# A change to a kernel

A Trainium2 kernel in raw Bass. Each change is traced through the code before it is run; then its result is given, and at the end why.

## The inputs

From the reference program:

~~~python
kernel_name = 'mk_adaln_d2_jaxref_r8_752cd1'
~~~

The reference program's inputs, by name, type and shape:

~~~text
L0_attn_x: float32 [4, 256, 256]
L0_attn_Wq: float32 [256, 2048]
L0_attn_Wk: float32 [256, 2048]
L0_attn_Wv: float32 [256, 2048]
L0_attn_Wz: float32 [256, 2048]
L0_attn_Wa: float32 [256, 16]
L0_attn_Wb: float32 [256, 16]
L0_attn_conv_q_w: float32 [2048, 4]
L0_attn_conv_k_w: float32 [2048, 4]
L0_attn_conv_v_w: float32 [2048, 4]
L0_attn_norm_w: float32 [2048]
L0_attn_Wout: float32 [2048, 256]
L0_ffn_lut: float32 [16]
L0_ffn_gate_idx: int32 [688, 256]
L0_ffn_up_idx: int32 [688, 256]
L0_ffn_down_idx: int32 [256, 688]
L0_c: float32 [4, 256]
L0_wmod: float32 [256, 1536]
L1_attn_wq_codes: float32 [256, 2048]
L1_attn_wq_scales: float32 [8, 2048]
L1_attn_bq: float32 [2048]
L1_attn_wk_codes: float32 [256, 2048]
L1_attn_wk_scales: float32 [8, 2048]
L1_attn_bk: float32 [2048]
L1_attn_wv_codes: float32 [256, 2048]
L1_attn_wv_scales: float32 [8, 2048]
L1_attn_bv: float32 [2048]
L1_attn_wo_codes: float32 [2048, 256]
L1_attn_wo_scales: float32 [64, 256]
L1_attn_bo: float32 [256]
L1_ffn_norm_w: float32 [256]
L1_ffn_gate_w: float32 [32, 256]
L1_ffn_w13: float32 [32, 256, 256]
L1_ffn_w2: float32 [32, 128, 256]
L1_ffn_shared_gate_w: float32 [256, 128]
L1_ffn_shared_up_w: float32 [256, 128]
L1_ffn_shared_down_w: float32 [128, 256]
L1_c: float32 [4, 256]
L1_wmod: float32 [256, 1536]
~~~

## The kernel

This version passes the check below. Parts that the changes do not touch are left out, as marked.

~~~python
from contextlib import ExitStack
import concourse.bass as bass
from concourse import mybir
ALU = mybir.AluOpType
ACT = mybir.ActivationFunctionType
AX = mybir.AxisListType
F32 = mybir.dt.float32
F32R = mybir.dt.float32r
I32 = mybir.dt.int32
U32 = mybir.dt.uint32
P = 128
B, S, D = 4, 256, 256
T = B * S
KC = D // P
NT = T // P
H, HD, TAPS = 16, 128, 4
PAD = TAPS - 1
BAND = T + B * PAD
INTER, LUT = 688, 16
MT = -(-INTER // P)
# ... lines 21 to 28 stand in the diff
EW = 3 * D
SCALE = float(HD) ** -0.5
assert LW * H == LUTC and HD == P
# ... lines 32 to 34 left out
M_CW, M_NW, M_WBA, M_BQKV, M_BO, M_RMS, M_GW = 0, 192, 208, 272, 320, 322, 324
M_ALL = 324 + KC * E
def build(nc, a, out, b_rows, code_rows):
    ctx = ExitStack()
    named = {}
    def sg(name):
        if name not in named:
            named[name] = ctx.enter_context(nc.semaphore(name))
        return named[name]
    def norm(tag, step, k=KC - 1):
        order = [t for t in ("n0", "r0", "n1", "n2", "n3", "n4")
                 if t not in {"mean": "r0 n4", "centred": "r0 n4", "scaled": "r0 n4", "out": "r0 n4", "sq": "r0", "var": "r0", "rows": "r0", "rows_sb": "r0"}
# ... lines 47 to 50 left out
    def sb(name, cols, dt=F32):
        return ctx.enter_context(nc.sbuf_tensor(name, [P, cols], dt))[:, :]
# ... lines 53 to 56 left out
    with ctx:
        psum = ctx.enter_context(nc.psum_tensor("psum", [P, 8 * 512], F32))[:, :]
        def bank(i, n=512):
            return psum[:, i * 512:i * 512 + n]
# ... lines 61 to 66 stand in the diff
        iota_e, tok_id = cst[:, C_IOTA:C_IOTA + E], cst[:, C_TOK:C_TOK + NT]
        small = sb("small", 680)
        used = [0]
        def few(n):
            v = small[:, used[0]:used[0] + n]
            used[0] += n
            assert used[0] <= 640
            return v
        mod = [few(6 * KC * B), few(6 * KC * B)]
        msgn, mabs = few(6 * KC * B), few(6 * KC * B)
        stat, rstd, neg_half = few(NT), few(NT), few(2 * NT)
        ct = [few(KC * B), few(KC * B)]
        a_tok, a_head = few(H * NT), few(NT)
        ssq_s, rqk0, rqk1 = few(2 * NT), few(2 * NT), few(2 * NT)
# ... lines 81 to 89 stand in the diff
            o, v = base, []
            for n in sizes:
                v.append(of[:, o:o + n])
                o += n
            assert o <= ARENA, o
# ... lines 95 to 114 stand in the diff
        p0, p1 = carve(512, 512, base=10 * T)
        pt_h, pt_l = carve(4 * 512, 4 * 512, base=11 * T, of=arena_r)
        code, scl, w10, w11 = carve(QKV, QKV, QKV, QKV, base=15 * T)
        wqh0, wqh1, wql0, wql1 = carve(QK, QK, QK, QK, base=15 * T + 4 * QKV, of=arena_r)
        (wo_c,) = carve(H * D, base=15 * T + 4 * QKV + 4 * QK)
        (wo_s,) = carve(H * D, base=9 * T)
# ... lines 121 to 123 left out
        (xr, we0, we1, cb0, cb1, sg0, sg1, aa0, aa1, ov, code_t, oh, lg, ex, mk, eqs, pos, tot, m8, mi, mif) = carve(
            KC * T, EW, EW, T, T, T, T, T, T, T, T, NT * E, NT * E, NT * E, NT * E, NT * E, NT * E, NT * E,
            NT * 8, NT * 8, NT * 8, base=5 * T)
# ... lines 127 to 132 left out
        t_star = small[0:1, 640:640 + NE].bitcast(I32)
# ... lines 134 to 158 left out
        def var_pe(pe, tag):
            for k in range(KC):
                pe.wait_ge(*norm(tag, "sq", k))
                for t in range(NT):
                    i = nc.tensor.matmul(bank(2)[0:2 * NT, 0:P], select(t), ln_sq[:, k * T + t * P:k * T + t * P + P],
                                         start=(t == 0 and k == 0), stop=(t == NT - 1 and k == KC - 1))
            i.then_inc(norm(tag, "rows")[0], 1)
            pe.wait_ge(*norm(tag, "rows_sb"))
            nc.tensor.transpose(bank(3)[:, 0:2 * NT], ln_b[0:2 * NT, 0:P], ident[0:2 * NT, 0:2 * NT])\
                .then_inc(norm(tag, "var")[0], 1)
        def spread_pe(pe, tag):
            pe.wait_ge(*norm(tag, "diag"))
            for n in range(2):
                i = nc.tensor.matmul(bank(4 + n), ones, ln_b[:, n * 512:n * 512 + 512], start=True, stop=True)
            i.then_inc(norm(tag, "spread")[0], 1)
        def square_act(act, tag, src, ready):
            for k in range(KC):
                act.wait_ge(*norm(*ready, k))
                nc.scalar.activation(chunk(ln_sq, k), chunk(src, k), ACT.Square).then_inc(norm(tag, "sq")[0], 1)
        def centre_dve(dve, tag):
            dve.wait_ge(*norm(tag, "mean"))
            for k in range(KC):
                nc.vector.tensor_tensor(chunk(ln_c, k), chunk(x_t, k), psum[:, 0:T], ALU.subtract)\
                    .then_inc(norm(tag, "centred")[0], 1)
        def stat_dve(dve, tag, eps):
            dve.wait_ge(*norm(tag, "rows"))
            nc.vector.tensor_copy(ln_b[0:2 * NT, 0:P], bank(2)[0:2 * NT, 0:P]).then_inc(norm(tag, "rows_sb")[0], 1)
            dve.wait_ge(*norm(tag, "var"))
            nc.vector.tensor_scalar(stat, bank(3)[:, 0:NT], 1.0 / D, eps, ALU.mult, ALU.add).then_inc(norm(tag, "stat")[0], 1)
        def diag_dve(dve, tag):
            dve.wait_ge(*norm(tag, "rstd"))
            nc.vector.tensor_tensor(by_tile(ln_b), over_tiles(ident, NT), over_cols(rstd, P), ALU.mult)\
# ... lines 191 to 194 left out
        def modulate_dve(dve, tag, l, w_shift, w_scale):
            dve.wait_ge(*norm(tag, "spread"))
            for k in range(KC):
                nc.vector.tensor_tensor(chunk(ln_c, k), chunk(ln_c, k), psum[:, 4 * 512:4 * 512 + T], ALU.mult)\
                    .then_inc(norm(tag, "scaled")[0], 1)
            for k in range(KC):
                dve.wait_ge(*norm(tag, "scaled", k))
                for b in range(B):
                    c = slice(k * T + b * S, k * T + b * S + S)
                    i = nc.vector.tensor_scalar(h_t[:, c], ln_c[:, c], modv(l, w_scale, k, b), modv(l, w_shift, k, b),
                                                ALU.mult, ALU.add)
# ... lines 206 to 214 left out
            spread_pe(pe, tag)
        def residual_dve(dve, done, l, w, y, k):
            for b in range(B):
# ... lines 218 to 228 stand in the diff
            return psum[:, 4 * 512 + i * P:4 * 512 + i * P + P]
        def s_seam(b):
            return psum[:, 4 * 512 + T + b * PAD:4 * 512 + T + b * PAD + PAD]
        def turns0(eng, turn):
            turn(0, 0, 0, (1,))
            turn(1, 0, 1, (1, 2))
            with eng.Fori(1, H // 2) as i:
# ... lines 236 to 239 left out
        def turns1(eng, turn):
            turn(0, 0, 0, (1,))
            turn(1, 0, 1, (1, 2))
            with eng.Fori(1, H // 2) as i:
# ... lines 244 to 246 left out
        def since(h, n):
            return not isinstance(h, int) or h >= n
# ... lines 249 to 251 left out
        def _(sp):
            sp.dma_start(ct[0], a["c0"]).then_inc(sg("in_c"), 16)
            sp.dma_start(ct[1], a["c1"]).then_inc(sg("in_c"), 16)
            sp.dma_start(x_t, a["x"]).then_inc(sg("in_x"), 16)
            sp.dma_start(cst, a["cst"]).then_inc(sg("in_cst"), 16)
            sp.dma_start(wmod[0], a["wmod0"]).then_inc(sg("in_wmod0"), 16)
# ... lines 258 to 273 stand in the diff
                sp.dma_start(gate[:, 0:T], b_rows[bass.ds(h, 1), :].broadcast_to([P, T])).then_inc(sg("a0_b"), 16)
                for s in "qk":
                    if since(h, 1):
                        sp.wait_ge(sg("a0_rope_" + s), h)
                    sp.wait_ge(sg("a0_conv_" + s), 3 * h + 3)
                    sp.dma_start(sw[s][0:64, :], c_[s][64:128, :]).then_inc(sg("a0_sw_" + s), 16)
                    sp.dma_start(sw[s][64:128, :], c_[s][0:64, :]).then_inc(sg("a0_sw_" + s), 16)
# ... lines 281 to 291 stand in the diff
                turn(2 * i, i, 0, True)
                turn(2 * i + 1, i, 1, True)
# ... lines 294 to 305 stand in the diff
                for g in range(4):
                    sp.dma_start(scl[32 * g:32 * g + 32, :], a["qkv_scales"][h][g:g + 1, :].broadcast_to([32, QKV]))\
                        .then_inc(sg("a1_code"), 16)
            load1(0)
            sp.dma_start(wo_c, a["wo_codes"]).then_inc(sg("in_wo"), 16)
            for g in range(4):
                sp.dma_start(wo_s[32 * g:32 * g + 32, :], a["wo_scales"][g:g + 1, :].broadcast_to([32, H * D]))\
# ... lines 313 to 316 left out
            def load_up(e, par):
                sp.dma_start(we[par][:, 0:2 * D], a["w_moe"][e][:, 0:2 * D]).then_inc(sg(f"moe_w13_{par}"), 16)
            def load_down(e, par):
                sp.dma_start(we[par][:, 2 * D:EW], a["w_moe"][e][:, 2 * D:EW]).then_inc(sg(f"moe_w2_{par}"), 16)
            def load_code(e, par):
                sp.dma_start(code_b[par], code_rows[bass.ds(e, 1), :].broadcast_to([P, T])).then_inc(sg(f"moe_c{par}"), 16)
# ... lines 323 to 334 left out
            def load_e(e, par, ahead=True):
# ... lines 336 to 339 left out
                if ahead:
# ... lines 341 to 346 left out
            load_e(NE - 2, 1, ahead=False)
            load_e(NE - 1, 0, ahead=False)
# ... lines 349 to 353 left out
        def _(pe):
# ... lines 355 to 393 left out
            def turn(h, hh, par, st):
                def w(j, k):
                    return wh[par][:, (j * KC + k) * P:(j * KC + k) * P + P]
                if 1 in st:
                    pe.wait_ge(sg(f"a0_w{par}"), 16 * (hh + 1))
# ... lines 399 to 409 left out
                if 3 in st:
# ... lines 411 to 414 left out
                    t.then_inc(sg("a0_gT"), 1)
# ... lines 416 to 424 left out
                if 2 in st:
                    pe.wait_ge(sg("a0_rope_q"), h)
                    pe.wait_ge(sg("a0_rope_k"), h)
                    if since(h, 2):
                        pe.wait_ge(sg("a0_gT_sb"), h - 1)
# ... lines 430 to 449 left out
                if 1 in st:
                    for j, s in enumerate("qk"):
                        pe.wait_ge(sg("a0_sq_" + s), h + 1)
                        if since(h, 1) and j == 0:
# ... lines 454 to 474 left out
            pe.wait_ge(sg("a0_gT_sb"), H)
            pe.wait_ge(sg("a0_sqo"), H)
            def out_project(w, between=lambda: None):
                for m in range(KC):
                    for n in range(2):
                        for h in range(H):
                            i = nc.tensor.matmul(bank(2 * m + n), w[:, h * D + m * P:h * D + m * P + P],
                                                 G[:, h * T + n * 512:h * T + n * 512 + 512], start=(h == 0), stop=(h == H - 1))
                    i.then_inc(sg("attn_out"), 1)
                    if m == 0:
                        between()
# ... lines 486 to 495 stand in the diff
                for o in range(KC):
                    for n in range(2):
                        i = nc.tensor.matmul(bank(4 + 2 * o + n), lut_w[0:r, 2 * UPC + m * D + o * P:2 * UPC + m * D + o * P + P],
                                             hsb[m % 2][0:r, n * 512:n * 512 + 512], start=(m == 0), stop=(m == MT - 1))
                    i.then_inc(sg("f_down"), 1)
            for m in range(MT):
# ... lines 502 to 504 left out
                project(slot(0), lambda k: lut_w[:, k * INTER + m * P:k * INTER + m * P + r], r).then_inc(sg("f_g"), 1)
                if m:
                    pe.wait_ge(sg("f_h"), m)
                project(slot(1), lambda k: lut_w[:, UPC + k * INTER + m * P:UPC + k * INTER + m * P + r], r)\
# ... lines 509 to 514 left out
            def project_by_halves(dst, par, j):
                for n in range(2):
                    for k in range(KC):
                        w, c = slice((j * KC + k) * P, (j * KC + k) * P + P), slice(k * T + n * 512, k * T + n * 512 + 512)
# ... lines 519 to 521 left out
            def turn1(h, hh, par, st):
# ... lines 523 to 525 left out
                def scores(b):
                    if b < 2:
                        if since(h, 2):
# ... lines 529 to 531 left out
                    for i in range(2):
                        c = slice(b * S + i * P, b * S + i * P + P)
# ... lines 534 to 536 left out
                def turned(b):
                    pe.wait_ge(sg("a1_norm"), 4 * (h - 1) + b + 1)
                    if b >= 2 or since(h, 2):
# ... lines 540 to 604 left out
            def up_e(e, par):
                pe.wait_ge(sg("moe_w13_hi"), e + 1)
                pe.wait_ge(sg("moe_w13_lo"), e + 1)
                for j, (ready, done) in enumerate((("moe_silu", "moe_g"), ("moe_gu", "moe_u"))):
# ... lines 609 to 615 left out
                    i.then_inc(sg(done), 1)
# ... lines 617 to 658 left out
        def _(act):
# ... lines 660 to 664 left out
            nc.scalar.activation(ba_sb, psum[0:2 * H, 4 * 512:4 * 512 + T], ACT.Copy).then_inc(sg("ba_sb"), 1)
            def turn(h, hh, par, st):
                def cw(w, j):
                    return par_in[:, bass.ds(M_CW + (w * H + h) * TAPS + j, 1)]
                def silu_and_tap(w, s, dst):
# ... lines 670 to 678 left out
                    elif since(h, 1):
# ... lines 680 to 682 left out
                    nc.scalar.activation(by_batch(dst), by_batch(u[s])[:, :, 0:S], ACT.Copy, scale=cw(w, 0))\
                        .then_inc(sg("a0_tap_" + s), 1)
                if 1 in st:
                    if not since(h, 1):
# ... lines 687 to 689 left out
                if 3 in st:
                    act.wait_ge(sg("a0_gT"), h - 1)
                    nc.scalar.activation(G[:, bass.ds((h - 2) * T, T)], psum[:, 4 * 512:4 * 512 + T], ACT.Copy,
                                         scale=par_in[:, bass.ds(M_NW + h - 2, 1)]).then_inc(sg("a0_gT_sb"), 1)
                if 1 in st:
                    silu_and_tap(1, "k", ck)
                    silu_and_tap(2, "v", cv[par])
                    for s in "qk":
                        act.wait_ge(sg("a0_conv_" + s), 3 * h + 3)
                        if since(h, 1):
# ... lines 700 to 702 left out
                    if since(h, 2):
                        act.wait_ge(sg("a0_gT"), h - 1)
                    nc.scalar.activation(sz[par], slot(1), ACT.Silu).then_inc(sg("a0_silu_z"), 1)
                    act.wait_ge(sg("a0_ab"), h + 1)
                    nc.scalar.activation(gate, gate, ACT.Tanh, scale=0.5).then_inc(sg("a0_tanh"), 1)
                if 2 in st:
                    act.wait_ge(sg("a0_vT"), h)
                    if since(h, 2):
                        act.wait_ge(sg("a0_o"), h - 1)
                    act.wait_ge(sg("a0_rqk"), h)
                    for i in range(NT):
                        c = slice(i * P, i * P + P)
                        m = nc.scalar.activation(v_tok[:, c], slot(0)[:, c], ACT.Copy,
                                                 scale=rqk[1 - par][:, NT + i:NT + i + 1])
                    m.then_inc(sg("a0_v_tok"), 1)
                    act.wait_ge(sg("a0_o"), h)
                    if since(h, 2):
                        act.wait_ge(sg("a0_sqo"), h - 1)
                    for i in range(NT):
                        if i == NT // 2:
                            m.then_inc(sg("a0_sqo_lo"), 1)
                            act.wait_ge(sg("a0_g_hi"), h)
                        m = nc.scalar.activation(junk[:, i * P:i * P + P], slot(1)[:, i * P:i * P + P], ACT.Square, scale=rqk[1 - par][:, i:i + 1],
# ... lines 726 to 731 stand in the diff
            for m in range(MT):
                r = min(P, INTER - m * P)
                act.wait_ge(sg("f_g"), m + 1)
                if m:
                    act.wait_ge(sg("f_h"), m)
                nc.scalar.activation(gsb[0:r, :], slot(0)[0:r, :], ACT.Silu).then_inc(sg("f_silu"), 1)
            square_act(act, "n2", ln_c, ("n2", "centred"))
            def turn1(h, hh, par, st):
                old = 1 - par
                def expo(b):
# ... lines 742 to 745 left out
                    elif since(h, 2):
                        act.wait_ge(sg("a1_T"), n - 1)
                    for i in range(2):
                        e = nc.scalar.activation(prob[b % 2][:, i * S:i * S + S], bank(4 + b % 2)[:, i * S:i * S + S], ACT.Exp,
                                                 bias=nmax[:, 2 * b + i:2 * b + i + 1], scale=SCALE,
# ... lines 751 to 761 left out
                if 1 in st:
                    act.wait_ge(sg("a1_q"), h + 1)
                    nc.scalar.activation(q_h[par], slot(0), ACT.Identity, bias=par_in[:, bass.ds(M_BQKV + h, 1)])\
# ... lines 765 to 770 left out
                if 1 in st:
                    act.wait_ge(sg("a1_k"), h + 1)
                    nc.scalar.activation(k_h, slot(1), ACT.Identity, bias=par_in[:, bass.ds(M_BQKV + H + h, 1)])\
# ... lines 774 to 786 left out
            def upper_13(e, par, hh):
                act.wait_ge(sg(f"moe_w13_{par}"), 16 * (hh + 1))
                if since(e, 2):
                    act.wait_ge(sg("moe_u"), e - 1)
                nc.scalar.activation(eh[par][:, 0:2 * D], we[par][:, 0:2 * D], ACT.Copy).then_inc(sg("moe_w13_hi"), 1)
# ... lines 792 to 800 left out
            nc.scalar.activation(code_t[0:E, :], psum[0:E, 4 * 512:4 * 512 + T], ACT.Copy).then_inc(sg("moe_codeT"), 1)
            def expert(e, par, hh, ahead=True):
                act.wait_ge(sg("moe_g"), e + 1)
                if since(e, 2):
                    act.wait_ge(sg("moe_gu"), e - 1)
                nc.scalar.activation(sgl[par], slot(0), ACT.Silu).then_inc(sg("moe_silu"), 1)
                act.wait_ge(sg(f"moe_w2_{par}"), 16 * (hh + 1))
                if since(e, 2):
                    act.wait_ge(sg("moe_down"), e - 1)
                nc.scalar.activation(eh[par][:, 2 * D:EW], we[par][:, 2 * D:EW], ACT.Copy).then_inc(sg("moe_w2_hi"), 1)
                act.wait_ge(sg("moe_act"), 2 * (e + 1))
                nc.scalar.activation(aa_h[par], aa[par], ACT.Copy).then_inc(sg("moe_hi"), 1)
                if ahead:
                    upper_13(e + 2, par, hh + 1)
# ... lines 815 to 820 left out
            expert(NE - 2, 1, NE // 2 - 1, ahead=False)
            expert(NE - 1, 0, NE // 2, ahead=False)
        @block.vector
        def _(dve):
            def modulation(l):
                dve.wait_ge(sg("mod_ps"), l + 1)
                n = KC * B
                done = sg("mod")
                nc.vector.tensor_copy(mod[l], bank(6 + l)[:, 0:6 * n]).then_inc(done, 1)
                dve.wait_ge(done, 4 * l + 1)
                for w in (CA, CB):
                    nc.vector.tensor_scalar(mod[l][:, w * n:w * n + n], mod[l][:, w * n:w * n + n], 1.0, None, ALU.add)
                for w in (GA, GB):
                    g = slice(w * n, w * n + n)
                    nc.vector.tensor_scalar(msgn[:, g], mod[l][:, g], 0.0, 2.0, ALU.is_ge, ALU.mult)
                    i = nc.vector.tensor_scalar(mabs[:, g], mod[l][:, g], -1.0, 0.25, ALU.mult, ALU.max)
                i.then_inc(done, 1)
                dve.wait_ge(done, 4 * l + 2)
                for w in (GA, GB):
                    g = slice(w * n, w * n + n)
                    i = nc.vector.tensor_tensor(mabs[:, g], mabs[:, g], mod[l][:, g], ALU.max)
                i.then_inc(done, 1)
                dve.wait_ge(done, 4 * l + 3)
                for w in (GA, GB):
                    g = slice(w * n, w * n + n)
                    i = nc.vector.scalar_tensor_tensor(mod[l][:, g], msgn[:, g], -1.0, mabs[:, g], ALU.add, ALU.mult)
                i.then_inc(done, 1)
                dve.wait_ge(done, 4 * l + 4)
            dve.wait_ge(sg("in_x"), 16)
            dve.wait_ge(sg("in_cst"), 16)
            centre_dve(dve, "n0")
# ... lines 852 to 862 stand in the diff
            nc.vector.tensor_copy(a_tok.rearrange("p (h i) -> p h i", i=NT),
                                  bank(6)[:, 0:NT * 2 * H].rearrange("p (i c) -> p c i", c=2 * H)[:, H:2 * H, :])\
                .then_inc(sg("a_sb"), 1)
            dve.wait_ge(sg("in_par"), 16)
            def turn(h, hh, par, st):
                def conv(w, s, dst):
                    dve.wait_ge(sg("a0_tap_" + s), h + 1)
                    for j in range(1, TAPS):
                        if j > 1:
                            dve.wait_ge(sg("a0_conv_" + s), 3 * h + j - 1)
                        nc.vector.scalar_tensor_tensor(by_batch(dst), by_batch(u[s])[:, :, j:j + S],
                                                       par_in[:, bass.ds(M_CW + (w * H + h) * TAPS + j, 1)],
                                                       by_batch(dst), ALU.mult, ALU.add).then_inc(sg("a0_conv_" + s), 1)
# ... lines 876 to 890 stand in the diff
                    dve.wait_ge(sg("a0_tanh"), h)
                    nc.vector.scalar_tensor_tensor(by_tile(gm[:, 0:T]), by_tile(gate[:, 0:T]), 1.0, over_tiles(mask, NT),
                                                   ALU.add, ALU.mult)
                    nc.vector.scalar_tensor_tensor(seams(gm), seams(gate), 1.0, over_tiles(seam, B), ALU.add, ALU.mult)\
# ... lines 895 to 897 left out
                if 2 in st:
                    dve.wait_ge(sg("a0_ssqT"), h)
                    if since(h, 2):
# ... lines 901 to 907 stand in the diff
                    dve.wait_ge(sg("a0_gm"), h)
                    if since(h, 2):
                        dve.wait_ge(sg("a0_o"), h - 1)
                    nc.vector.tensor_tensor(A, psum[:, 4 * 512:4 * 512 + BAND], gm, ALU.mult).then_inc(sg("a0_A"), 1)
# ... lines 912 to 918 stand in the diff
                    nc.vector.tensor_copy(rows_sb[0:2 * NT, :], bank(7)[0:2 * NT, 0:P]).then_inc(sg("a0_rows_sb"), 1)
                if 2 in st:
                    dve.wait_ge(sg("a0_o"), h)
                    dve.wait_ge(sg("a0_silu_z"), h)
                    for n in range(NT):
# ... lines 924 to 927 left out
                        c = slice(i * P, i * P + P)
                        m = nc.vector.scalar_tensor_tensor(sz[1 - par][:, c], slot(1)[:, c], rqk[1 - par][:, i:i + 1],
                                                           sz[1 - par][:, c], ALU.mult, ALU.mult)
# ... lines 931 to 934 left out
            dve.wait_ge(sg("a0_sqo"), H)
            nc.vector.tensor_reduce(stat, ss_all.rearrange("p (h i) -> p i h", i=NT), AX.X, ALU.add).then_inc(sg("rms_sum"), 1)
# ... lines 937 to 951 stand in the diff
                    dve.wait_ge(sg("rms_sb"), 1)
                nc.vector.tensor_tensor(chunk(ln_c, k), slot(k), rb, ALU.mult).then_inc(sg("y"), 1)
                dve.wait_ge(sg("y"), k + 1)
                residual_dve(dve, "x_new", 0, GA, ln_c, k)
            dve.wait_ge(sg("x_new"), KC)
            layer_norm_dve(dve, "n1", 0, SB_, CB)
            for m in range(MT):
# ... lines 959 to 963 left out
                nc.vector.tensor_tensor(hsb[m % 2][0:r, :], slot(1)[0:r, :], gsb[0:r, :], ALU.mult).then_inc(sg("f_h"), 1)
            for k in range(KC):
                dve.wait_ge(sg("f_down"), KC * (MT - 1) + k + 1)
                residual_dve(dve, "x_new", 0, GB, psum[:, 4 * 512:8 * 512], k)
            dve.wait_ge(sg("x_new"), 2 * KC)
            layer_norm_dve(dve, "n2", 1, SA, CA)
            for k in range(KC):
                dve.wait_ge(sg("in_hi"), k + 1)
                nc.vector.tensor_tensor(chunk(hh_l, k), chunk(h_t, k), chunk(hh_h, k).bitcast(F32), ALU.subtract)\
                    .then_inc(sg("in_lo"), 1)
            def turn1(h, hh, par, st):
                old = 1 - par
                def peak(b):
# ... lines 977 to 981 left out
                    nc.vector.tensor_scalar(m, m, -SCALE, None, ALU.mult).then_inc(sg("a1_nmax"), 1)
                def normed(b):
# ... lines 984 to 987 left out
                    for i in range(2):
                        p = prob[b % 2][:, i * S:i * S + S]
                        m = nc.vector.tensor_scalar(p, p, rinv[:, 2 * b + i:2 * b + i + 1], None, ALU.mult)
                    m.then_inc(sg("a1_norm"), 1)
                def lower(n, dst, src, upper, bias=None):
                    dve.wait_ge(sg("a1_hi"), 3 * h + n)
                    if bias is None:
                        m = nc.vector.tensor_tensor(dst, src, upper.bitcast(F32), ALU.subtract)
                    else:
                        m = nc.vector.scalar_tensor_tensor(dst, src, par_in[:, bass.ds(M_BQKV + bias, 1)], upper.bitcast(F32),
                                                           ALU.add, ALU.subtract)
# ... lines 999 to 1025 left out
                if 2 in st:
                    dve.wait_ge(sg("a1_o"), h)
                    nc.vector.tensor_scalar(G[:, bass.ds((h - 1) * T, T)], slot(1), par_in[:, bass.ds(M_BQKV + 2 * H + h - 1, 1)],
                                            None, ALU.add).then_inc(sg("a1_o_sb"), 1)
# ... lines 1030 to 1046 left out
            def done(ins):
# ... lines 1048 to 1072 left out
            nc.vector.tensor_scalar(tot, mk, 1.0, None, ALU.mult).then_inc(sg("moe_mask"), 1)
            done(nc.vector.tensor_tensor(ex, ex, mk, ALU.mult))
            done(nc.vector.tensor_reduce(sm, v3["ex"], AX.X, ALU.add))
            done(nc.vector.reciprocal(sm, sm))
            done(nc.vector.tensor_tensor(v3["ex"], v3["ex"], over_cols(sm, E), ALU.mult))
            dve.wait_ge(sg("moe_count"), 1)
            done(nc.vector.tensor_copy(tot, bank(6, NT * E)))
            for t in range(1, NT - 1):
                done(nc.vector.tensor_tensor(tot[:, t * E:t * E + E], tot[:, t * E:t * E + E], tot[:, (t - 1) * E:t * E], ALU.add))
            nc.vector.tensor_copy(pos[:, 0:E], bank(5)[:, 0:E])
            done(nc.vector.tensor_tensor(pos[:, E:NT * E], bank(5)[:, E:NT * E], tot[:, 0:(NT - 1) * E], ALU.add))
            nc.vector.scalar_tensor_tensor(oh, pos, float(CAP - 1), mk, ALU.is_equal, ALU.mult).then_inc(sg("moe_oh"), 1)
            done(nc.vector.tensor_scalar(eqs, pos, float(CAP), -2.0, ALU.is_ge, ALU.mult))
            nc.vector.scalar_tensor_tensor(ex, eqs, 1.0, ex, ALU.add, ALU.mult).then_inc(sg("moe_code"), 1)
            dve.wait_ge(sg("pool_set"), 2)
            dve.wait_ge(sg("moe_star_ps"), 1)
            done(nc.vector.tensor_copy(t_star[:, 0:E], bank(7)[0:1, 0:E]))
            nc.vector.tensor_scalar(m8, m8, 1.0, None, ALU.mult).then_inc(sg("moe_star"), 1)
            def expert(e, par, hh):
                dve.wait_ge(sg("moe_u"), e + 1)
                dve.wait_ge(sg("moe_silu"), e + 1)
                dve.wait_ge(sg(f"moe_c{par}"), 16 * (hh + 1))
                if since(e, 2):
                    dve.wait_ge(sg("moe_lo"), e - 1)
                nc.vector.tensor_tensor(aa[par], slot(1), sgl[par], ALU.mult).then_inc(sg("moe_gu"), 1)
                star = dve.value_load(t_star[0:1, bass.ds(e, 1)], min_val=0, max_val=T - 1)
                dve.wait_ge(sg("moe_gu"), e + 1)
                nc.vector.tensor_copy(a_star[:, 0:1], aa[par][:, bass.ds(star, 1)]).then_inc(sg("moe_star_sb"), 1)
                dve.wait_ge(sg("moe_star_sb"), e + 1)
                nc.vector.tensor_scalar(ov, code_b[par], 0.0, a_star[:, 0:1], ALU.min, ALU.mult)
                nc.vector.scalar_tensor_tensor(aa[par], code_b[par], 0.0, aa[par], ALU.max, ALU.mult).then_inc(sg("moe_act"), 1)
                dve.wait_ge(sg("moe_act"), 2 * e + 1)
                nc.vector.tensor_tensor(aa[par], aa[par], ov, ALU.subtract).then_inc(sg("moe_act"), 1)
# ... lines 1106 to 1111 left out
            for k in range(KC):
                dve.wait_ge(sg("moe_down"), NE + k)
                nc.vector.tensor_tensor(chunk(ln_c, k), psum[:, (4 + 2 * k) * 512:(6 + 2 * k) * 512], chunk(h_t, k), ALU.add)\
                    .then_inc(sg("y"), 1)
                dve.wait_ge(sg("y"), 2 * KC + k + 1)
                residual_dve(dve, "y_out", 1, GB, ln_c, k)
        @block.gpsimd
        def _(pool):
            nc.gpsimd.memset(neg_half, -0.5).then_inc(sg("pool_set"), 1)
# ... lines 1121 to 1132 stand in the diff
            i = nc.gpsimd.memset(rows_sb, 0.0)
            i.then_inc(sg("pool_set"), 1)
            pool.wait_ge(sg("a_sb"), 1)
            pool.wait_ge(sg("in_cst"), 16)
            def turn(h, hh, par, st):
                def blocks(t):
# ... lines 1139 to 1157 stand in the diff
                    nc.gpsimd.tensor_tensor(seams(gate), by_batch(gate[:, 0:T])[:, :, P:P + PAD],
                                            over_cols(a_head.rearrange("p (b j) -> p b j", j=2)[:, :, 0], PAD),
                                            ALU.mult).then_inc(sg("a0_ab_seam"), 1)
                    pool.wait_ge(sg("a0_ab_seam"), h + 1)
                    nc.gpsimd.tensor_tensor(blocks(gate), blocks(gate), over_cols(a_head, P), ALU.mult).then_inc(sg("a0_ab"), 1)
                if 2 in st:
                    pool.wait_ge(sg("a0_ssq_s"), h)
                    if since(h, 2):
# ... lines 1166 to 1168 left out
                if 1 in st:
                    for j, s in enumerate("qk"):
                        pool.wait_ge(sg("a0_conv_" + s), 3 * h + 3)
                        if since(h, 1):
                            pool.wait_ge(sg("a0_S"), h)
                        nc.gpsimd.tensor_tensor(by_batch(rot[s]), by_batch(c_[s]), over_tiles(cos_t, B), ALU.mult)\
                            .then_inc(sg("a0_rc_" + s), 1)
# ... lines 1176 to 1187 stand in the diff
                if since(h, 2):
                    pool.wait_ge(sg("a1_v"), h - 1)
                nc.gpsimd.tensor_tensor(w1[par], code, scl, ALU.mult).then_inc(sg("a1_wmul"), 1)
            def weights_lower(h, par):
                pool.wait_ge(sg("a1_w_hi"), h + 1)
                nc.gpsimd.tensor_tensor(w1_l[par], w1[par][:, 0:QK], w1_h[par].bitcast(F32), ALU.subtract)\
# ... lines 1194 to 1196 left out
            nc.gpsimd.tensor_tensor(wo_c, wo_c, wo_s, ALU.mult).then_inc(sg("a1_womul"), 1)
# ... lines 1198 to 1210 left out
            def lower_13(e, par):
                pool.wait_ge(sg("moe_w13_hi"), e + 1)
                if since(e, 2):
                    pool.wait_ge(sg("moe_u"), e - 1)
                nc.gpsimd.tensor_tensor(el[par][:, 0:2 * D], we[par][:, 0:2 * D], eh[par][:, 0:2 * D].bitcast(F32), ALU.subtract)\
                    .then_inc(sg("moe_w13_lo"), 1)
            def lower(e, par, ahead=True):
                pool.wait_ge(sg("moe_w2_hi"), e + 1)
                if since(e, 2):
                    pool.wait_ge(sg("moe_down"), e - 1)
                nc.gpsimd.tensor_tensor(el[par][:, 2 * D:EW], we[par][:, 2 * D:EW], eh[par][:, 2 * D:EW].bitcast(F32),
                                        ALU.subtract).then_inc(sg("moe_w2_lo"), 1)
                pool.wait_ge(sg("moe_hi"), e + 1)
                nc.gpsimd.tensor_tensor(aa_l[par], aa[par], aa_h[par].bitcast(F32), ALU.subtract).then_inc(sg("moe_lo"), 1)
                if ahead:
# ... lines 1226 to 1229 left out
            nc.gpsimd.tensor_tensor(xr_l, xr, xr_h.bitcast(F32), ALU.subtract).then_inc(sg("in_lo"), 1)
# ... lines 1231 to 1238 left out
def kernel(**inputs):
# ... lines 1240 to 1261 left out
    idx = np.zeros((P, LUTC), np.int32)
# ... lines 1263 to 1304 left out
~~~

## The check

Each version is built for the chip and then run in the instruction-level simulator with its race detector on. The run must end, and the outputs must be finite and agree with the reference within bounds. A version can fail by a data race, a semaphore race, a deadlock, NaN or inf, wrong values, a read of memory that it has not written, or a refusal by the build. The simulator fills memory that was never written with NaN and refuses most reads of bytes that still belong to an earlier tile.

## Change 1, to the kernel above

~~~diff
--- before.py
+++ after.py
@@ -21,8 +21,10 @@
 UPC = KC * INTER
 LUTC = 2 * UPC + MT * D
 LW = LUTC // H
-LTURN = LUT // 2
 LPRE, LPOST = 2 * LW, 6 * LW
+LC = 336
+LCH = -(-LUTC // LC)
+PAIRS = LUT // 2
 E, TOPK, CAP = 32, 4, 256
 NE = E + 1
 QKV = 3 * KC * P
@@ -61,6 +63,7 @@
         x_t, h_t = sb("x_t", KC * T), sb("h_t", KC * T)
         cst, par_in = sb("cst", C_ALL), sb("par_in", M_ALL)
         lut_w, lut_w_r = twice("lut_w", LUTC)
+        lut_idx = lut_w.bitcast(I32)
         ident, ones, inv_d = cst[:, C_ID:C_ID + P], cst[:, C_ONE:C_ONE + P], cst[:, C_INV:C_INV + P]
         strict, mask, seam = cst[:, C_STRICT:C_STRICT + P], cst[:, C_MASK:C_MASK + P], cst[:, C_SEAM:C_SEAM + PAD]
         cos_t, sin_t = cst[:, C_COS:C_COS + S], cst[:, C_SIN:C_SIN + S]
@@ -81,9 +84,9 @@
         rqk = [rqk0, rqk1]
         ss_all = few(H * NT)
         nmax, rsum, rinv = few(8), few(8), few(8)
-        lut = few(LUT)
+        lut, lut_step = few(LUT), few(PAIRS)
         a_star = few(2)
-        ARENA = 25408
+        ARENA = 24832
         arena, arena_r = twice("arena", ARENA)
         G, halves = twice("G", H * T)
         def carve(*sizes, base=0, of=arena):
@@ -95,20 +98,18 @@
             return v
         UW = B * (S + PAD)
         (uq, uk, uv, cq, ck, cv0, cv1, swq, swk, qr, kr, sqq, sqk, sz0, sz1, gate, gm, A, v_tok, junk,
-         wh0, wh1, lidx, lt_all, lacc, rows_sb) = carve(
+         rows_sb, wh0, wh1) = carve(
             UW, UW, UW, T, T, T, T, T, T, T, T, T, T, T, T, BAND, BAND, BAND, T, T,
-            4 * KC * P, 4 * KC * P, LW, LTURN * LW, LW, P)
+            P, 4 * KC * P, 4 * KC * P)
         u, c_ = {"q": uq, "k": uk, "v": uv}, {"q": cq, "k": ck}
         sw, rot, sqr = {"q": swq, "k": swk}, {"q": qr, "k": kr}, {"q": sqq, "k": sqk}
         cv, sz, wh = [cv0, cv1], [sz0, sz1], [wh0, wh1]
-        lt = [lt_all[:, j * LW:j * LW + LW] for j in range(LTURN)]
-        lidx_i = lidx.bitcast(I32)
         wmod = [G[:, 0:KC * 6 * D], G[:, KC * 6 * D:2 * KC * 6 * D]]
         ba_sb = G[0:2 * H, 2 * KC * 6 * D:2 * KC * 6 * D + T]
-        (pre_idx, pre_tmp) = carve(LPRE, LUT * LPRE, base=5 * T)
-        ln_c, ln_sq, ln_b, rb, gsb, hsb0, hsb1, post_idx, post_tmp = carve(KC * T, KC * T, T, T, T, T, T, LPOST, 4 * LPOST)
-        post = [post_tmp[:, j * LPOST:j * LPOST + LPOST] for j in range(4)]
-        (wout,) = carve(H * D, base=ARENA - P - (LTURN + 2) * LW - 8 * KC * P)
+        ln_c, ln_sq, ln_b, rb, gsb, hsb0, hsb1, lv0, lv1, lb0, lb1 = carve(
+            KC * T, KC * T, T, T, T, T, T, (PAIRS - 1) * LC, (PAIRS - 1) * LC, LC, LC)
+        lut_v, lut_b0 = [lv0, lv1], [lb0.bitcast(I32), lb1.bitcast(I32)]
+        (wout,) = carve(H * D, base=ARENA - 56 - H * D)
         hsb = [hsb0, hsb1]
         QK = 2 * KC * P
         (qh0, qh1, ql0, ql1, k_h, k_l, vh0, vh1, vl0, vl1) = carve(*[T] * 10, of=arena_r)
@@ -218,11 +219,10 @@
                 c = slice(k * T + b * S, k * T + b * S + S)
                 i = nc.vector.scalar_tensor_tensor(x_t[:, c], y[:, c], modv(l, w, k, b), x_t[:, c], ALU.mult, ALU.add)
             i.then_inc(sg(done), 1)
-        def post_sum(eng, ops, j, done, c):
-            tail = lut_w[:, LUTC - LPOST:LUTC][:, c]
-            if j > 1:
-                eng.wait_ge(sg(done), j - 1)
-            ops.tensor_tensor(tail, post[0][:, c] if j == 1 else tail, post[j % 4][:, c], ALU.add).then_inc(sg(done), 1)
+        def lut_cols(c):
+            return c * LC, min(LC, LUTC - c * LC)
+        def lut_bit(k, n):
+            return psum[:, 6 * 512 + (k - 1) * LC:6 * 512 + (k - 1) * LC + n].bitcast(I32)
         def slot(i):
             return psum[:, i * T:i * T + T]
         def s_block(i):
@@ -258,16 +258,15 @@
             sp.dma_start(wmod[1], a["wmod1"]).then_inc(sg("in_wmod1"), 16)
             sp.dma_start(par_in, a["par_in"]).then_inc(sg("in_par"), 16)
             sp.dma_start(lut, a["lut"].broadcast_to([P, LUT])).then_inc(sg("in_lut"), 16)
-            sp.dma_start(pre_idx.bitcast(I32), a["idx_pre"]).then_inc(sg("in_idx"), 16)
-            sp.dma_start(lidx_i, a["idx"][0]).then_inc(sg("a0_idx"), 16)
             for par in range(2):
                 sp.dma_start(wh[par], a["w_qkvz"][par]).then_inc(sg(f"a0_w{par}"), 16)
+            sp.dma_start(lut_idx[:, 0:LPRE], a["idx_pre"]).then_inc(sg("in_idx"), 16)
+            sp.dma_start(lut_idx[:, LPRE:LUTC - LPOST].rearrange("p (h c) -> p h c", c=LW),
+                         a["idx"].rearrange("h p c -> p h c")).then_inc(sg("in_idx"), 16)
+            sp.dma_start(lut_idx[:, LUTC - LPOST:LUTC], a["idx_post"]).then_inc(sg("in_idx"), 16)
             sp.wait_ge(sg("ba_sb"), 1)
             sp.dma_start(b_rows, ba_sb[0:H, :]).then_inc(sg("b_rows"), 16)
             sp.wait_ge(sg("b_rows"), 16)
-            def lut_out(h, hh):
-                sp.wait_ge(sg("a0_lut_add"), LTURN * (h + 1))
-                sp.dma_start(lut_w[:, bass.ds(LPRE + hh * LW, LW)], lacc).then_inc(sg("a0_lut_out"), 16)
             def turn(h, hh, par, ahead):
                 if since(h, 1):
                     sp.wait_ge(sg("a0_gm"), h)
@@ -281,11 +280,6 @@
                 if ahead:
                     sp.wait_ge(sg("a0_z"), h + 1)
                     sp.dma_start(wh[par], a["w_qkvz"][h + 2]).then_inc(sg(f"a0_w{par}"), 16)
-                if par == 1:
-                    lut_out(h, hh)
-                    if ahead:
-                        sp.wait_ge(sg("a0_lut_tmp"), LTURN * (h + 1))
-                        sp.dma_start(lidx_i, a["idx"][hh + 1]).then_inc(sg("a0_idx"), 16)
             turn(0, 0, 0, True)
             turn(1, 0, 1, True)
             with sp.Fori(1, H // 2 - 1) as i:
@@ -294,12 +288,8 @@
             turn(H - 2, H // 2 - 1, 0, False)
             turn(H - 1, H // 2 - 1, 1, False)
             sp.wait_ge(sg("a0_z"), H)
-            sp.wait_ge(sg("a0_lut_out"), 16 * (H // 2))
             sp.dma_start(wout, a["w_out"]).then_inc(sg("in_wout"), 16)
-            sp.wait_ge(sg("a0_gT_sb"), H)
-            sp.dma_start(post_idx.bitcast(I32), a["idx_post"]).then_inc(sg("in_idx"), 16)
-            sp.wait_ge(sg("lut_post_dve"), LUT - 1)
-            sp.wait_ge(sg("lut_post_pool"), LUT - 1)
+            sp.wait_ge(sg("lut_done"), LCH)
             sp.wait_ge(sg("attn_out"), KC)
             def load1(h):
                 sp.dma_start(code, a["qkv_codes"][h]).then_inc(sg("a1_code"), 16)
@@ -486,10 +476,7 @@
             out_project(wout, lambda: spread_pe(pe, "r0"))
             layer_norm_pe(pe, "n1", 0)
             pe.wait_ge(*norm("n1", "out"))
-            pe.wait_ge(sg("lut_pre"), LUT - 1)
-            pe.wait_ge(sg("a0_lut_out"), 16 * (H // 2))
-            pe.wait_ge(sg("lut_post_dve"), LUT - 1)
-            pe.wait_ge(sg("lut_post_pool"), LUT - 1)
+            pe.wait_ge(sg("lut_done"), LCH)
             def down(m):
                 r = min(P, INTER - m * P)
                 pe.wait_ge(sg("f_h"), m + 1)
@@ -726,6 +713,18 @@
                                                  accum_out=ss_all[:, bass.ds((h - 1) * NT + i, 1)])
                     m.then_inc(sg("a0_sqo"), 1)
             turns0(act, turn)
+            for c in range(LCH):
+                o, n = lut_cols(c)
+                act.wait_ge(sg("lut_b0"), c + 1)
+                if c >= 2:
+                    act.wait_ge(sg("lut_done"), c - 1)
+                for p in range(1, PAIRS):
+                    i = nc.scalar.activation(lut_v[c % 2][:, (p - 1) * LC:(p - 1) * LC + n], lut_b0[c % 2][:, 0:n], ACT.Identity,
+                                             bias=lut[:, 2 * p:2 * p + 1], scale=lut_step[:, p:p + 1])
+                i.then_inc(sg("lut_v"), 1)
+                act.wait_ge(sg("lut_bits"), c + 1)
+                nc.scalar.activation(lut_w[:, o:o + n], lut_b0[c % 2][:, 0:n], ACT.Identity, bias=lut[:, 0:1],
+                                     scale=lut_step[:, 0:1]).then_inc(sg("lut_v0"), 1)
             act.wait_ge(*norm("r0", "spread"))
             nc.scalar.activation(rb, psum[:, 4 * 512:4 * 512 + T], ACT.Copy).then_inc(sg("rms_sb"), 1)
             square_act(act, "n1", ln_c, ("n1", "centred"))
@@ -852,11 +851,6 @@
             modulation(0)
             stat_dve(dve, "n0", 1e-5)
             diag_dve(dve, "n0")
-            dve.wait_ge(sg("in_lut"), 16)
-            dve.wait_ge(sg("in_idx"), 16)
-            for j in range(LUT):
-                nc.vector.tensor_scalar(pre_tmp[:, j * LPRE:j * LPRE + LPRE], pre_idx.bitcast(I32), float(j), lut[:, j:j + 1],
-                                        ALU.is_equal, ALU.mult).then_inc(sg("lut_tmp"), 1)
             modulate_dve(dve, "n0", 0, SA, CA)
             modulation(1)
             dve.wait_ge(sg("ba_ps"), 2)
@@ -876,15 +870,6 @@
                 def rope(s):
                     dve.wait_ge(sg("a0_rs_" + s), h + 1)
                     nc.vector.tensor_tensor(rot[s], rot[s], sw[s], ALU.add).then_inc(sg("a0_rope_" + s), 1)
-                def look(js):
-                    for j in js:
-                        if j == 0 and par == 0:
-                            dve.wait_ge(sg("a0_idx"), 16 * (hh + 1))
-                        if j == 0 and since(h, 1):
-                            dve.wait_ge(sg("a0_lut_add"), LTURN * h)
-                        n = par * LTURN + j
-                        nc.vector.tensor_scalar(lt[j], lidx_i, float(n), lut[:, n:n + 1], ALU.is_equal, ALU.mult)\
-                            .then_inc(sg("a0_lut_tmp"), 1)
                 def seams(t):
                     return t[:, T:BAND].rearrange("p (b j) -> p b j", j=PAD)
                 if 2 in st:
@@ -901,7 +886,6 @@
                         dve.wait_ge(sg("a0_rqk"), h - 1)
                     nc.vector.tensor_scalar(ssq_s, bank(7)[:, P:P + 2 * NT], 1e-24, None, ALU.max).then_inc(sg("a0_ssq_s"), 1)
                 if 1 in st:
-                    look(range(0, LTURN // 2))
                     conv(1, "k", ck)
                 if 2 in st:
                     dve.wait_ge(sg("a0_S"), h)
@@ -912,7 +896,6 @@
                 if 1 in st:
                     conv(2, "v", cv[par])
                     rope("q")
-                    look(range(LTURN // 2, LTURN))
                     dve.wait_ge(sg("a0_ssq"), h + 1)
                     if since(h, 1):
                         dve.wait_ge(sg("a0_ssqT"), h)
@@ -937,15 +920,40 @@
             dve.wait_ge(sg("rms_sum"), 1)
             nc.vector.tensor_scalar(stat, stat, 1.0 / (H * HD), 1e-6, ALU.mult, ALU.add).then_inc(norm("r0", "stat")[0], 1)
             diag_dve(dve, "r0")
-            dve.wait_ge(sg("in_idx"), 32)
-            for j in range(LUT):
-                if j >= len(post):
-                    dve.wait_ge(sg("lut_post_pool"), max(1, j - len(post)))
-                nc.vector.tensor_scalar(post[j % 4], post_idx.bitcast(I32), float(j), lut[:, j:j + 1],
-                                        ALU.is_equal, ALU.mult).then_inc(sg("lut_tmp"), 1)
-                if j:
-                    dve.wait_ge(sg("lut_tmp"), LUT + j + 1)
-                    post_sum(dve, nc.vector, j, "lut_post_dve", slice(0, LPOST // 2))
+            dve.wait_ge(sg("in_lut"), 16)
+            dve.wait_ge(sg("in_idx"), 48)
+            lut2 = lut.rearrange("p (j i) -> p j i", i=2)
+            nc.vector.tensor_tensor(lut_step, lut2[:, :, 1], lut2[:, :, 0], ALU.subtract)
+            def low_bit(c):
+                o, n = lut_cols(c)
+                if c >= 2:
+                    dve.wait_ge(sg("lut_v0"), c - 1)
+                nc.vector.tensor_scalar(lut_b0[c % 2][:, 0:n], lut_idx[:, o:o + n], 1, None, ALU.bitwise_and)\
+                    .then_inc(sg("lut_b0"), 1)
+            dve.wait_ge(sg("a0_gT"), H)
+            low_bit(0)
+            for c in range(LCH):
+                o, n = lut_cols(c)
+                if c + 1 < LCH:
+                    low_bit(c + 1)
+                if c:
+                    dve.wait_ge(sg("lut_done"), c)
+                for k in range(1, 4):
+                    i = nc.vector.tensor_scalar(lut_bit(k, n), lut_idx[:, o:o + n], 1 << k, None, ALU.bitwise_and)
+                i.then_inc(sg("lut_bits"), 1)
+                dve.wait_ge(sg("lut_bits"), c + 1)
+                dve.wait_ge(sg("lut_v"), c + 1)
+                def v(p):
+                    return lut_v[c % 2][:, (p - 1) * LC:(p - 1) * LC + n] if p else lut_w[:, o:o + n]
+                for k in range(1, 4):
+                    for p in range(PAIRS - (1 << k), -1, -(1 << k)):
+                        if k == 1 and p == 0:
+                            dve.wait_ge(sg("lut_v0"), c + 1)
+                        i = nc.vector.copy_predicated(v(p), lut_bit(k, n), v(p + (1 << (k - 1))))
+                    if k < 3:
+                        i.then_inc(sg("lut_sel"), 1)
+                        dve.wait_ge(sg("lut_sel"), 2 * c + k)
+                i.then_inc(sg("lut_done"), 1)
             for k in range(KC):
                 dve.wait_ge(sg("attn_out"), k + 1)
                 if k == 0:
@@ -1121,12 +1129,6 @@
             nc.gpsimd.memset(small[0:1, 640:640 + NE].bitcast(I32), 0).then_inc(sg("pool_set"), 1)
             pool.wait_ge(sg("pool_set"), 1)
             rstd_pool(pool, "n0")
-            for j in range(1, LUT):
-                pool.wait_ge(sg("lut_tmp"), j + 1)
-                if j > 1:
-                    pool.wait_ge(sg("lut_pre"), j - 1)
-                nc.gpsimd.tensor_tensor(lut_w[:, 0:LPRE], pre_tmp[:, 0:LPRE] if j == 1 else lut_w[:, 0:LPRE],
-                                        pre_tmp[:, j * LPRE:j * LPRE + LPRE], ALU.add).then_inc(sg("lut_pre"), 1)
             pool.wait_ge(*norm("n0", "out"))
             for s in "qkv":
                 nc.gpsimd.memset(by_batch(u[s])[:, :, 0:PAD], 0.0)
@@ -1139,19 +1141,9 @@
                     return by_tile(t[:, 0:T])
                 def seams(t):
                     return t[:, T:BAND].rearrange("p (b j) -> p b j", j=PAD)
-                def add(js):
-                    for j in js:
-                        if j == 0 and par == 0:
-                            continue
-                        pool.wait_ge(sg("a0_lut_tmp"), LTURN * h + j + 1)
-                        if j == 1 and par == 0:
-                            if since(h, 1):
-                                pool.wait_ge(sg("a0_lut_out"), 16 * hh)
-                            nc.gpsimd.tensor_tensor(lacc, lt[0], lt[1], ALU.add).then_inc(sg("a0_lut_add"), 2)
-                        else:
-                            pool.wait_ge(sg("a0_lut_add"), LTURN * h + j)
-                            nc.gpsimd.tensor_tensor(lacc, lacc, lt[j], ALU.add).then_inc(sg("a0_lut_add"), 1)
-                if 1 in st:
+                if 1 in st:
+                    if since(h, 1):
+                        pool.wait_ge(sg("a0_ab"), h)
                     nc.gpsimd.tensor_copy(a_head, a_tok[:, bass.ds(h * NT, NT)]).then_inc(sg("a0_a"), 1)
                     pool.wait_ge(sg("a0_a"), h + 1)
                     pool.wait_ge(sg("a0_b"), 16 * (h + 1))
@@ -1176,12 +1168,8 @@
                         pool.wait_ge(sg("a0_sw_" + s), 32 * (h + 1))
                         nc.gpsimd.tensor_tensor(by_batch(sw[s]), by_batch(sw[s]), over_tiles(sin_t, B), ALU.mult)\
                             .then_inc(sg("a0_rs_" + s), 1)
-                        add(range(j * LTURN // 2, (j + 1) * LTURN // 2))
             turns0(pool, turn)
             rstd_pool(pool, "r0")
-            for j in range(1, LUT):
-                pool.wait_ge(sg("lut_tmp"), LUT + j + 1)
-                post_sum(pool, nc.gpsimd, j, "lut_post_pool", slice(LPOST // 2, LPOST))
             rstd_pool(pool, "n1")
             def weights(h, par):
                 pool.wait_ge(sg("a1_code"), 80 * (h + 1))
~~~

### Trace

1. Hunks in order.
   - Constants: `LTURN` goes; `LC = 336`, `LCH`, `PAIRS = 8` come.
   - `lut_idx` is an I32 view of `lut_w`. `lut_step` is 8 columns of `small`. `ARENA` goes from 25408 to 24832.
   - Carving: the old lookup buffers go, `rows_sb` moves, and `lv0/lv1/lb0/lb1` and a new `wout` base appear.
   - `post_sum` goes; `lut_cols` and `lut_bit` (PSUM banks 6 and 7) come.
   - SP: three index DMAs on `in_idx`; `lut_out` and the waits on old semaphores go; a wait on `lut_done` comes.
   - PE: four waits become `lut_done >= LCH`.
   - ACT: a loop on `lut_v`, `lut_v0`.
   - DVE: `look`, pre and post lookups go; a select tree on `lut_b0`, `lut_bits`, `lut_sel`, `lut_done` comes.
   - Pool: the pre, per-turn and post adds go; a wait on `a0_ab` comes.

2. Sizes. `UPC` = 2·688 = 1376, `LUTC` = 2752 + 6·256 = 4288, `LW` = 268, `LCH` = 13. Chunks 0 to 11 have 336 columns, and chunk 12 starts at 4032 with 256. `small`: 192 for modulation, 240 after `ct`, 376 after `a_head`, 424 after `rqk1`, 552 after `ss_all`, 576 after `rinv`, 592 after `lut`, 600 after `lut_step`, 602 after `a_star`. The assert at 640 holds.

3. Arena. Head buffers: 3·1036 + 12·1024 = 15396, plus 3·1036 = 18504, plus 2048 = 20552, `rows_sb` to 20680, `wh0/wh1` to 22728. Second layout: 9216 after `hsb1`, `lv0` to 11568, `lv1` to 13920, `lb0` to 14256, `lb1` to 14592. `wout` covers 20680 to 24776, exactly above `rows_sb`. The attention layout ends at 15360 + 3072 + 2048 + 4096 = 24576, under 24832, and the MoE layout at 18880. The printed carves fit; lines 121 to 123 and 127 to 132 are left out.

4. Does `wout` hit live `wh`? SP waits `a0_z >= H` before the load, so every reading projection has finished. `rows_sb` ends where `wout` begins. Closed.

5. Who writes `lut_idx` before the first read? The three DMAs cover 0 to 536, 536 to 2680 (8·268, split `(h c)`), and 2680 to 4288. That is all 4288 columns. DVE waits `in_idx >= 48`, the full total of three 16s, and nobody waits on an intermediate value. The Trainium skill's warning about sharing one semaphore between DMAs in flight applies to intermediate counts; here only the total is used. The earlier code took `a["idx"][hh + 1]` up to index 7, so eight blocks fit.

6. Do `lv` and `lb` overwrite live head buffers? They lie over the tail of `swk`, over `qr`, `kr`, `sqq`, `sqk`, `sz0` and part of `sz1`. DVE passes `dve.wait_ge(sg("a0_gT"), H)` before `low_bit(0)`. Matmuls complete in program order, so the H-th transpose leaves no earlier PE reader of `sz`, `rot` or `sqr`. The last Pool writes to `sw` and `rot` precede DVE's own `rope`, through `a0_rs_`. ACT first writes `lut_v[0]` after `lut_b0 >= 1`, hence after the same wait. Closed.

7. PSUM. `lut_bit` for k = 1, 2, 3 covers offsets 0–336, 336–672, 672–1008 from bank 6. The middle one spans two banks, within one partition row; earlier DVE operands such as `psum[:, 0:T]` span banks too. Could PE touch banks 6 or 7 meanwhile? The seams of `s_seam` (bank 6) and the rows in bank 7 are written by turns no later than the last `a0_gT`, which DVE awaited. `out_project` uses banks 0 to 3, `spread_pe` for r0 banks 4 and 5. The down projection's banks 4 to 7 come after `pe.wait_ge(sg("lut_done"), LCH)`. ACT touches no bank 6 or 7 in its loop. No collision in the printed lines.

8. Operand legality. The bit writes to PSUM are 4-byte I32. Each `copy_predicated` has one PSUM tensor (the mask) and SBUF data starting at partition 0, so the skill's rule on two PSUM inputs for VectorE is kept. `bitwise_and` has I32 in and out with immediates 1, 2, 4, 8, and the skill says raw-bit AND is exact. The ACT input is I32 0 or 1, converted; bias and scale are [P, 1] columns. The skill does not say which mask dtypes the builder takes; this remains a small doubt.

9. Loop, c = 0. DVE writes `lut_b0[0]` and `lut_b0[1]` (`lut_b0` = 2), then three bit masks, `lut_bits` = 1. ACT, past `lut_b0 >= 1`, writes seven `lut_v` blocks, `lut_v` = 1, waits `lut_bits >= 1`, and overwrites `lut_w[:, 0:336]`, `lut_v0` = 1. All reads of those indices, in `low_bit(0)` and the masks, precede `lut_bits` = 1. DVE at k = 1 handles p = 6, 4, 2, then waits `lut_v0 >= 1` and handles p = 0. It then waits `lut_sel >= 1`; k = 2 handles p = 4, 0 and waits `lut_sel >= 2`; k = 3 handles p = 0 and raises `lut_done` to 1.

10. Middle trip c = 6. `low_bit(7)` waits `lut_v0 >= 6`, so ACT's chunk 5 has finished reading slot 1. DVE waits `lut_done >= 6` before rewriting the masks. ACT waited `lut_done >= 5` before `lut_v[0]`, which is chunk 4's completion, the previous user of slot 0. `lut_sel` targets are 13 and 14. Last trip c = 12: no `low_bit(13)`, n = 256, `lut_done` = 13 = `LCH`. All waits are met by earlier trips or by earlier steps of the same trip, so there is no cycle.

11. Values. For pair p, ACT gives `lut[2p] + b0·(lut[2p+1] − lut[2p])`, a rounding away from the entry. Bit 1 takes v(p+1), bit 2 v(p+2), bit 3 v(4): exactly pair idx >> 1. Within a level no block is both written and read by another select: 6←7, 4←5, 2←3, 0←1. Good.

12. `lut_step` carries no increment. ACT's first read follows `lut_b0 >= 1`, raised by a later DVE instruction. DVE is strict FIFO, and the skill describes the next op as starting once the pipe empties, except where an op is not held. `low_bit(0)` completes later in the same pipe. The printed code relies on the last op's increment likewise in `modulation`, where the two loops share one. The suspicion closes with that reliance.

13. Transitive orders lost with the removed waits. Pool's overwrite of `a_head` used to follow its adds; the new `pool.wait_ge(sg("a0_ab"), h)` covers the previous read. `rot` rewriting still waits `a0_S >= h`, and PE awaited `a0_rope_q` and `a0_rope_k` before it, covering DVE's `rope`. Gate reload goes through SP's `a0_gm`. Pool's block 2 waits `a0_ssq_s >= h`, which DVE raises after the whole previous turn, later than the old `a0_lut_tmp`. Lines 1166 to 1168 are left out. DVE's `rope` waits `a0_rs_`, unchanged.

14. After the loop. ACT reaches `rms_sb` once chunk 12 is done; DVE waits for it only at k = 0 of the residual, after its own loop. PE's `out_project` needs neither loop. SP loads `wo_s` at 9216, over `lv0`, only after `lut_done >= 13`. PE reads `lut_w` after `lut_done`, which follows every ACT write through `lut_v0`. No deadlock.

15. Weighing: no fault follows from the printed lines. The riskiest new access is ACT's in-place write of `lut_w` over indices DVE is still decoding; `act.wait_ge(sg("lut_bits"), c + 1)` closes it. The remaining doubts are operand acceptance of `copy_predicated` with an I32 PSUM mask and orders in unprinted lines. The forecast is a pass.

Verdict before the run: it passes the check (chance of passing: 80 in 100).

### Result

The version passed the check. It also gave the right result on a Trainium2 chip.

## Why change 1 passed

A near version failed with a data race:

~~~text
RaceCondition: Single-core race (core 0)
WRITE(small) without proper synchronization with prior op READ(small) which is Pool instruction #15, but this WRITE is only synchronized with Pool instructions through #14.
Prior Instruction I-4377 :  PL TensorTensor wait:S[a0_ab_seam]>=1 out=[dt.float32@arena_set+15396:[[24832, 128], [1, 1024]]] in=[dt.float32@arena_set+15396:[[24832, 128], [1, 1024]], dt.float32@small_set+368:[[680, 128], [1, 8], [0, 128]]] op=AluOpType.mult  update:S[a0_ab]++1
Current Instruction I-4386 :  PL TensorCopy out=[dt.float32@small_set+368:[[680, 128], [1, 8]]] in=[dt.float32@small_set+248:[[680, 128], [1, 8]]]  update:S[a0_a]++1
~~~

From that version to this one:

~~~diff
--- before.py
+++ after.py
@@ -931,4 +931,5 @@
                 nc.vector.tensor_scalar(lut_b0[c % 2][:, 0:n], lut_idx[:, o:o + n], 1, None, ALU.bitwise_and)\
                     .then_inc(sg("lut_b0"), 1)
+            dve.wait_ge(sg("a0_gT"), H)
             low_bit(0)
             for c in range(LCH):
@@ -1142,4 +1143,6 @@
                     return t[:, T:BAND].rearrange("p (b j) -> p b j", j=PAD)
                 if 1 in st:
+                    if since(h, 1):
+                        pool.wait_ge(sg("a0_ab"), h)
                     nc.gpsimd.tensor_copy(a_head, a_tok[:, bass.ds(h * NT, NT)]).then_inc(sg("a0_a"), 1)
                     pool.wait_ge(sg("a0_a"), h + 1)
~~~

The place that broke in the near version is `a_head`, whose protection went with the removed Pool `add` block. In one turn Pool reads `a_head` in the multiply that raises `a0_ab`; the next turn begins with `tensor_copy(a_head, ...)`, which overwrites it. Between the two the near version waits on `a0_conv_` and `a0_sw_`, but on nothing that shows the read complete.

Its message names the pair. I-4377 multiplies by `small_set+368` (`a_head`), waits `a0_ab_seam>=1`, which makes it turn 0, and raises `a0_ab`. I-4386 writes `small_set+368` from 248, which is `a_tok` at 240 plus 8, so turn 1. The write is synchronized through Pool #14, while the read is #15. The later wait on `a0_b` comes after the copy and cannot help.

`pool.wait_ge(sg("a0_ab"), h)` under `since(h, 1)` waits for that read's own increment. The other added line, `dve.wait_ge(sg("a0_gT"), H)`, is the wait that step 6 rests on; the message does not concern it, and no run here tests it alone. In the kernel before the change, the likely protection was `pool.wait_ge(sg("a0_lut_add"), LTURN * h + j)`, a wait on later Pool completions.

The rule comes from the message: Pool issue order alone does not order a write after an earlier Pool read. The Trainium skill says that consecutive Pool instructions are not a barrier between different Q7 cores. Here both operands span 128 partitions, so each core likely meets only its own data; no chip run of the near version is shown.

The trace in hindsight. The forecast was right. Step 13 decided it: it saw that the overwrite of `a_head` had followed the removed adds and that the new `a0_ab` wait covers the previous read. Step 15 ranked the in-place `lut_w` write as riskier, but the near version failed at `a_head`.

The recount agrees: `small` ends at 602, the arena layouts end at 22728, 14592, 24776, 24576 and 18880, and there are 13 chunks.

Step 12 closed on DVE's strict FIFO and the habit in `modulation`; the Trainium skill says the DRAIN is not a data-visibility fence, but here ACT waits on a semaphore, `lut_b0`, that the later DVE instruction raises. Steps 3, 7 and 13 leaned on left-out lines. The result settles the mask doubt of step 8 for the build, and the chip run gave the right result with it.

To carry over. When a change deletes a block of Pool work, list the Pool waits that went with it and check every buffer Pool rewrites each turn: the overwrite needs a wait or an explicit drain that covers the completion of Pool's own last read of it.
